# A change to a kernel

A Trainium2 kernel in raw Bass for eight cores. Each change is traced through the code before it is run; then its result is given, and at the end why.

## The inputs

From the reference program:

~~~python
kernel_name = 'mk_decoder_preln_d1_seqx_r8_8889a7'
~~~

The reference program's inputs, by name, type and shape, before any split over the cores:

~~~text
x: float32 [8, 256, 256]
ctx_2048: float32 [8, 1601, 256]
L0_attn_Wq: float32 [256, 2048]
L0_attn_Wk: float32 [256, 512]
L0_attn_Wv: float32 [256, 512]
L0_attn_Wo: float32 [2048, 256]
L0_xattn_q_w: float32 [256, 256]
L0_xattn_q_b: float32 [256]
L0_xattn_k_w: float32 [256, 256]
L0_xattn_k_b: float32 [256]
L0_xattn_v_w: float32 [256, 256]
L0_xattn_v_b: float32 [256]
L0_xattn_k_img_w: float32 [256, 256]
L0_xattn_k_img_b: float32 [256]
L0_xattn_v_img_w: float32 [256, 256]
L0_xattn_v_img_b: float32 [256]
L0_xattn_o_w: float32 [256, 256]
L0_xattn_o_b: float32 [256]
L0_xattn_norm_q_w: float32 [256]
L0_xattn_norm_k_w: float32 [256]
L0_xattn_norm_k_img_w: float32 [256]
L0_ffn_Wr: float32 [256, 8]
L0_ffn_Wg: float32 [8, 256, 256]
L0_ffn_Wu: float32 [8, 256, 256]
L0_ffn_Wd: float32 [8, 256, 256]
~~~

## The kernel

This version passes the check below. Parts that the changes do not touch are left out, as marked.

~~~python
import concourse.bass as bass
from concourse import mybir
from contextlib import ExitStack
F32 = mybir.dt.float32
BF16 = mybir.dt.bfloat16
F32R = mybir.dt.float32r
I32 = mybir.dt.int32
ALU = mybir.AluOpType
ACT = mybir.ActivationFunctionType
X_AXIS = mybir.AxisListType.X
P = 128
CORES, S, D = 8, 256, 256
NT = S // P
FT = D // P
LN_EPS, RMS_EPS = 1e-5, 1e-6
HQ, HKV, HD, WIN = 16, 4, 128, 64
NBLK = S // WIN
NSTEP = NBLK * 2
P_RING = 4
NH, XD = 16, 16
N_TXT, N_IMG = 1344, 257
NKEY = N_TXT + N_IMG
KT_TILES = -(-NKEY // P)
LAST = NKEY - (KT_TILES - 1) * P
MIX = N_TXT // P
HALF = N_TXT - MIX * P
NG = 4
HH = NH // 2
PHASES = [(0, 0), (1, 0), (0, 1), (1, 1)]
NPH = len(PHASES)
XSTEP = NPH * KT_TILES
PARTS = [(0, 0), (1, 0), (2, 0), (0, 1), (1, 1), (0, 2), (1, 2)]
QSLOT = [(0, 3), (3, 5), (5, 7)]
NPART = len(PARTS)
KROWS = XD * NPART
XROWS = KROWS + 2
MAXN = N_TXT // 3
MAX_CHUNKS = [(0, MAXN), (MAXN, MAXN), (2 * MAXN, MAXN), (N_TXT, N_IMG)]
NCHK = len(MAX_CHUNKS)
NO_SCORE = -3e38
XP_RING = 3
KW_RING = 3
CHUNKS = [(0, 2), (2, 4), (4, 6), (6, 8), (8, 10), (10, 11), (11, 13)]
NCH = len(CHUNKS)
NORM_BATCHES = [(0, 6), (6, 13)]
VW = XD + 1
E, F = 8, 256
W_RING = 4
W_RAW = 2
NEWTON = 3
def kinds_of(t):
    return [(0, 0, P)] if t < MIX else [(0, 0, HALF), (1, HALF, P)] if t == MIX else [(1, 0, key_count(t))]
def chunk_of(t):
    return next((j, t - t0) for j, (t0, t1) in enumerate(CHUNKS) if t0 <= t < t1)
def v_slots(t):
    return (t,) if t < MIX else (MIX, MIX + 1) if t == MIX else (t + 1,)
def key_count(t):
    return LAST if t == KT_TILES - 1 else P
def chunk_keys(j):
    return CHUNKS[j][0] * P, min(CHUNKS[j][1] * P, NKEY)
def key_kinds(j):
    k0, k1 = chunk_keys(j)
    return [(w, max(k0, a), min(k1, b)) for w, a, b in ((0, 0, N_TXT), (1, N_TXT, NKEY)) if max(k0, a) < min(k1, b)]
COPIED = [(0, 2, 3, 5, 6), (3,), (3,), (3,)]
COPIES = [(ph, h) for ph in range(NPH) for h in COPIED[ph]]
def maxima(ph):
    out, behind = [], []
    for h in range(HH):
        units = [("mx", ph, h, c) for c in range(NCHK)]
        out += units[:2] + behind + units[2:]
        behind = [("hm", ph, h)] if h in COPIED[ph] else []
    return out + behind
FRONT = [(("ak", 0), 0), (("ak", 1), 1), (("aq", 0), 1), (("aq", 1), 1), (("ak", 2), 1), (("ak", 3), 2), (("vt", 0), 1), (("vt", 1), 0),
         (("aq", 2), 1), (("aq", 3), 2), (("aq", 4), 1), (("kind",), 0), (("aq", 5), 1), (("aq", 6), 0), (("aq", 7), 0)]
class Context:
    def __init__(self):
        self.made, self.squared = 0, 0
        self.after = [(6, g) for g in ([("kr", 0)], [], [("sc", 0)], [("kt", 0), ("sc", 1), ("ks", 0)],
                                       [("kp", 0), ("kt", 1), ("sc", 2), ("ks", 1)], [("kp", 1), ("kt", 2), ("ks", 2)])]
        self.after += [(13, g) for g in ([("kr", 1), ("kp", 2)], [], [("sc", 3)], [("kt", 3), ("sc", 4)],
                                         [("ks", 3), ("kt", 4), ("sc", 5)], [("ks", 4), ("kt", 5), ("kp", 3), ("sc", 6)],
                                         [("ks", 5), ("kt", 6), ("kp", 4)], [("ks", 6), ("kp", 5)],
                                         [("kp", 6), ("krow",)] + [("kd", g) for g in range(NG)])]
    def product(self):
        t = self.made
        self.made += 1
        j, i = chunk_of(t)
        last = t + 1 == CHUNKS[j][1]
        return [("kv", t)] + self.squares(t) + ([("ct", j + 2)] if last and j + 2 < NCH else [])
    def squares(self, until):
        out = [("sq", t) for t in range(self.squared, until)]
        self.squared = until
        return out
    def next(self):
        if not self.after or self.after[0][0] > self.made:
            return []
        need, group = self.after.pop(0)
        return (self.squares(need) if self.squared < need else []) + group
def schedule():
    context = Context()
    ev = [("ln",), ("ct", 0)] + context.product() + [("xt",), ("ct", 1)]
# ... lines 102 to 106 left out
    def some(n):
        return [early.pop(0) for _ in range(min(n, len(early)))]
    behind = {3: [("o", 0, 0), ("o", 0, 1)], 4: [("o", 0, 2), ("o", 0, 3), ("x1", 0)], 5: [("xa", 0), ("xT", 0)], 6: [("q", 0), ("qsq", 0)],
              7: [("qr", 0)]}
    for i in range(-2, NSTEP):
# ... lines 112 to 114 left out
        ev += [("e", i + 1)] if 0 <= i + 1 < NSTEP else []
        ev += [("t", i)] if i >= 0 else []
        ev += [("v", i - 1)] if i >= 1 and i != 4 else []
        ev += context.next() + behind.get(i, [])
    while context.after:
        ev += context.next()
    ev += [("o", 1, 0), ("o", 1, 1), ("v", NSTEP - 1), ("qx", 0, 0), ("qx", 0, 1)]
    ev += [("o", 1, 2), ("qx", 0, 2), ("qx", 0, 3)] + some(8) + [("o", 1, 3)] + some(4) + [("x1", 1)]
    ev += some(5) + [("xa", 1)] + some(2) + [("xT", 1)] + some(2) + [("q", 1), ("qsq", 1)]
    ev += some(len(early)) + [("mred", 0), ("mpost", 0), ("qr", 1), ("wd", 0), ("wd", 1), ("wrd",), ("xb", 0), ("xb", 1)]
    mid = {s: [] for s in range(XSTEP)}
    end = {s: [] for s in range(XSTEP + 1)}
    for ph in range(1, NPH):
        s0, s1 = max(0, KT_TILES * (ph - 1) - 3), KT_TILES * ph - 3
        units = maxima(ph)
        for i, e in enumerate(units):
            at, part = divmod(i * (s1 - s0) * 3 // len(units), 3)
            (mid if part == 0 else end)[s0 + at].append(e)
        end[s1 - 1] += [("mred", ph)]
        end[s1] += [("mpost", ph)]
    for at, steps in ((2, [("qx", 1, 0), ("qx", 1, 1)]), (4, [("qx", 1, 2), ("qx", 1, 3)])):
        end[at] += steps
    for ph in range(NPH - 1):
        mid[KT_TILES * (ph + 1) + 2] += [("otr", ph)]
    for at, steps in ((30, [("atr", 0)]), (32, [("oproj", 0)]), (33, [("ln3", 0)]), (35, [("cT", 0)])):
        end[at] += steps
    for e, at in ((0, 14), (1, 24), (2, 32), (3, 40)):
        end[at] += [("ws", e), ("wd", e + W_RAW)]
    end[45] += [("wr",)]
    for s in range(XSTEP):
        ev += [("st", s)] + mid[s]
        if s:
            ev += [("pv", s - 1)]
        if s and s % KT_TILES == 0:
            ev += [("oev", s // KT_TILES - 1)]
        ev += end[s]
    ev += [("pv", XSTEP - 1), ("oev", NPH - 1), ("otr", NPH - 1), ("atr", 1), ("oproj", 1), ("ln3", 1), ("cT", 1)]
    for e in range(E + 1):
        if e < E:
            ev += [("gu", e)]
        if e == 0:
            ev += [("router",)]
        if e:
            ev += [("dn", e - 1)]
        if e < E:
            ev += [("hi", e)] + ([("gates",)] if e == 0 else [])
        if e and e - 1 + W_RING < E:
            ev += [("ws", e - 1 + W_RING)]
            if e - 1 + W_RING + W_RAW < E:
                ev += [("wd", e - 1 + W_RING + W_RAW)]
    return ev
SCHEDULE = schedule()
MISC1 = dict.fromkeys(("ct", "kv", "kt", "xT", "q", "qx", "mx", "mpost"), (6, 7))
MISC3 = dict.fromkeys(("mx", "mpost", "xT", "q", "qx", "otr", "atr", "oproj", "cT"), (4, 5, 7))
BANKS = [MISC1 | dict.fromkeys(("xt", "ak", "aq", "vt", "v"), (4, 5)) | {"s": (0, 1), "t": (2, 3)},
         MISC1 | {"v": (4,), "o": (5,), "s": (0, 1), "t": (2, 3), "mx": (0, 1, 2, 3)},
         MISC3 | {"st": (0, 2), "gu": (0, 2), "router": (7,), "dn": (4, 5)}]
O_BANK = 6
def bank_uses():
    used, turn, place, stretch, before = [0] * 8, {}, {}, 0, None
    for e in SCHEDULE:
        if e[0] == ("o", "st")[min(stretch, 1)] and stretch < 2:
            stretch, turn = stretch + 1, {}
            before = list(used)
        e = e[:2] if e[0] == "o" else e
        banks = BANKS[stretch].get(e[0])
        if banks and e not in place:
            k = turn.get(banks, 0)
            turn[banks] = k + 1
# ... lines 184 to 187 left out
PLACE, USED_BEFORE = bank_uses()
def decoder_layer(nc, a, out):
    ctx = ExitStack()
    with ctx:
        def sb(name, shape, dt=F32, stack=ctx):
            return stack.enter_context(nc.sbuf_tensor(name, shape, dt))
        def sem(name):
            return ctx.enter_context(nc.semaphore(name))
        X = sb("X", [P, NT, D])
        ident = sb("ident", [P, P])
        identb = sb("identb", [P, P], BF16)
        stats = sb("stats", [P, NT, 6])
        meanvar = sb("meanvar", [P, NT, 2])
        rstd = sb("rstd", [P, NT])
        newton_v = sb("newton_v", [P, KT_TILES])
        newton_h = sb("newton_h", [P, KT_TILES])
        newton_t = sb("newton_t", [P, KT_TILES])
        newton_y = sb("newton_y", [P, KT_TILES], I32)
        pool_newton = [sb(f"pool_newton_{n}", [P, KT_TILES]) for n in "vt"]
        minus_half = sb("minus_half", [P, KT_TILES])
        xo_w = sb("xo_w", [P, FT, D])
        xo_b = sb("xo_b", [P, D])
        Vc = sb("Vc", [P, KT_TILES + 1, NH, VW])
        ks01_made = sb("ks01_made", [P, 4 * NKEY])
        ks23_wq = sb("ks23_wq", [P, 4 * NKEY])
        KS = [m[:, :].bitcast(BF16).rearrange("p (g h n) -> p g h n", g=2, h=4) for m in (ks01_made, ks23_wq)]
        QS = sb("QS", [P, NG, 4, S], BF16)
        xq_w = sb("xq_w", [P, FT, D])
        xq_b = sb("xq_b", [P, D])
        norm_q = sb("norm_q", [P, D])
        xn = sb("xn", [P, NT, D])
        qraw = sb("qraw", [P, NT, D])
        qres = xn
        qparts = sb("qparts", [P, NT, NH, NPART, XD], BF16)
        sumsq_q = sb("sumsq_q", [P, NT])
        q_rstd = sb("q_rstd", [P, NT])
        xmax = sb("xmax", [P, NPH, HH, NCHK])
        mtop = sb("mtop", [P, 2, HH])
        mneg = sb("mneg", [P, 2 * HH])
        mT = sb("mT", [2 * HH, P], BF16)
        junk = sb("junk", [P, D])
        with ExitStack() as sa:
            XT = sb("XT", [P, FT, S], stack=sa)
            xT = XT
            made = ks01_made
            at = [k * FT * 2 * D for k in range(6)]
            xkv_w = [made[:, at[i]:at[i + 1]].rearrange("p (f n) -> p f n", f=FT) for i in range(2)]
            ctxT = made[:, at[2]:at[3]].rearrange("p (r f n) -> p r f n", r=2, f=FT)
            xkv_b = [made[:, at[3] + 2 * D * i:at[3] + 2 * D * (i + 1)] for i in range(2)]
            wk = made[:, at[4]:at[5]].rearrange("p (f n) -> p f n", f=FT)
            XN = made[:, at[5]:at[5] + NT * D].rearrange("p (t n) -> p t n", t=NT)
            maskf = made[:, at[5] + NT * D:at[5] + NT * D + 3 * P].rearrange("p (m n) -> p m n", m=3)
# ... lines 240 to 243 left out
            VT = wv_vt[:, FT * HKV * HD:].rearrange("p (h n) -> p h n", h=HKV)
            kw = wv_vt[:, 0:KW_RING * FT * 2 * P].rearrange("p (r f n) -> p r f n", r=KW_RING, f=FT)
            wo = sb("wo", [P, HQ, D], stack=sa)
            QT = sb("QT", [P, NBLK, HQ, WIN], stack=sa)
            KT = sb("KT", [P, HKV, S], stack=sa)
            V = sb("V", [P, 3, HKV * HD], stack=sa)
            PA = sb("PA", [P, P_RING, 512], stack=sa)
            PT = sb("PT", [P, 2, 512], stack=sa)
            OT = sb("OT", [P, HQ, S], stack=sa)
# ... lines 253 to 257 left out
            norm_k = sb("norm_k", [P, 2, FT], stack=sa)
            ctxk = sb("ctxk", [P, KT_TILES, D], stack=sa)
            kindf = OT[0:2, :, :].rearrange("p h n -> p (h n)")[:, 0:NKEY]
            kind = qparts[0:2, :, :, :, :].rearrange("p u h i d -> p (u h i d)")[:, 0:NKEY]
            sumsq = sb("sumsq", [P, KT_TILES], stack=sa)
            k_rstd = sb("k_rstd", [P, KT_TILES], stack=sa)
        with ExitStack() as sc:
            attnT = sb("attnT", [P, FT, S], stack=sc)
            XN3 = sb("XN3", [P, NT, D], stack=sc)
            XT3 = sb("XT3", [P, 2, FT, S], F32R, stack=sc)
            silu = sb("silu", [P, 2, FT * S], stack=sc)
            hf = sb("hf", [P, 2, FT * S], stack=sc)
            hT = sb("hT", [P, 2, 2, FT, S], F32R, stack=sc)
            PX = sb("PX", [P, XP_RING, 2, 512], stack=sc)
            Osb = sb("Osb", [P, 2, S], stack=sc)
            copied = sb("copied", [P, 2, NCHK - 1, MAXN], BF16, stack=sc)
            attn = sb("attn", [P, NT, D], stack=sc)
            oinv = sb("oinv", [P, 2, 2, 4], stack=sc)
            otmp = sb("otmp", [P, 2, 2, 64], stack=sc)
            wr = sb("wr", [P, FT, E], stack=sc)
            wrp = sb("wrp", [P, 2, FT, E], F32R, stack=sc)
            tri = sb("tri", [P, E, E], stack=sc)
            w3 = sb("w3", [P, W_RAW, 3, FT, F], stack=sc)
            w3p = sb("w3p", [P, W_RING, 2, 3, FT, F], F32R, stack=sc)
            logit = sb("logit", [P, NT, E], stack=sc)
            prob = sb("prob", [P, NT, E], stack=sc)
            beats = sb("beats", [P, NT, E, E], stack=sc)
            ties = sb("ties", [P, NT, E, E], stack=sc)
            rank = sb("rank", [P, NT, E], stack=sc)
            gate = sb("gate", [P, NT, E], stack=sc)
            top = sb("top", [P, NT], stack=sc)
            topsum = sb("topsum", [P, NT], stack=sc)
        psum = ctx.enter_context(nc.psum_tensor("psum", [P, 8, 512], F32))
        bank = [psum[:, b, :] for b in range(8)]
        bank_full = [sem(f"bank_full{b}") for b in range(8)]
        bank_free = [sem(f"bank_free{b}") for b in range(8)]
        chain, pool_chain = sem("chain"), sem("pool_chain")
        load_x, load_ident, load_mask = sem("load_x"), sem("load_ident"), sem("load_mask")
        load_k, load_v, load_o = sem("load_k"), sem("load_v"), sem("load_o")
        load_q = [sem(f"load_q{q}") for q in range(4)]
        load_kind, load_norm, load_xq, load_xo = sem("load_kind"), sem("load_norm"), sem("load_xq"), sem("load_xo")
        load_xkv = [sem("load_xkv_txt"), sem("load_xkv_img")]
        ctx_loaded = [sem(f"ctx_loaded{i}") for i in range(4)]
        const_ready = sem("const_ready")
        sums_cleared = sem("sums_cleared")
        v_init = sem("v_init")
        kind_cast, kind_rows = sem("kind_cast"), sem("kind_rows")
        xn_ready = sem("xn_ready")
        a_negmax, a_norm = sem("a_negmax"), sem("a_norm")
        sq_done, k_root, k_scaled = sem("sq_done"), sem("k_root"), sem("k_scaled")
        k_first, k_second, k_split = sem("k_first"), sem("k_second"), sem("k_split")
        ks_loaded = [sem(f"ks_loaded{g}") for g in range(NG)]
        b_xn, x_biased = sem("b_xn"), sem("x_biased")
        b_stats, b_root, q_root = sem("b_stats"), sem("b_root"), sem("q_root")
        qsq_done, q_parts, q_copied = sem("qsq_done"), sem("q_parts"), sem("q_copied")
        copied_part, copied_max = sem("copied_part"), sem("copied_max")
        mneg_ready, m_rows = sem("mneg_ready"), sem("m_rows")
        pv_done, o_evac, attn_part = sem("pv_done"), sem("o_evac"), sem("attn_part")
        load_w = [sem(f"load_w{i}") for i in range(W_RAW)]
        load_r, wr_split = sem("load_r"), sem("wr_split")
        w_hi, w_lo = sem("w_hi"), sem("w_lo")
        c_xn, c_xhi, c_shift, c_exp = sem("c_xn"), sem("c_xhi"), sem("c_shift"), sem("c_exp")
        c_silu, c_hhi, c_hlo = sem("c_silu"), sem("c_hhi"), sem("c_hlo")
        stored = sem("stored")
        block = ctx.enter_context(nc.Block())
        def wait_full(eng, *e):
            b, n = PLACE[e]
            eng.wait_ge(bank_full[b], n + 1)
        def wait_read(eng, *e):
            b, n = PLACE[e]
            eng.wait_ge(bank_free[b], n + 1)
        def wait_all_read(eng, steps):
            last = {}
            for e in steps:
                b, n = PLACE[e]
                last[b] = max(last.get(b, 0), n + 1)
            for b, n in sorted(last.items()):
                eng.wait_ge(bank_free[b], n)
        def link_on(eng, semaphore):
            count = [0]
            def link(ins):
                count[0] += 1
                ins.then_inc(semaphore, 1)
                eng.wait_ge(semaphore, count[0])
            return link
        @block.sync
        def _(sp):
            def load_heads(w, n, h0, h1, done):
                sp.dma_start(w[:, :, h0 * HD:h1 * HD],
                             a[n][:, h0 * HD:h1 * HD].rearrange("(f p) n -> p f n", p=P)).then_inc(done, 16)
            def wt(name):
                return a[name].rearrange("(f p) n -> p f n", p=P)
            c_ = a["ctx"]
            def load_text(t0, t1, done):
                sp.dma_start(ctxk[:, t0:t1, :], c_[N_IMG + t0 * P:N_IMG + t1 * P, :].rearrange("(t p) d -> p t d", p=P)).then_inc(done, 16)
# ... lines 353 to 355 left out
            def load_kv(i, s):
                sp.dma_start(xkv_w[i][:, :, 0:D], wt(f"wT_k{s}")).then_inc(load_xkv[i], 16)
                sp.dma_start(xkv_w[i][:, :, D:2 * D], wt(f"wT_v{s}")).then_inc(load_xkv[i], 16)
                sp.dma_start(xkv_b[i][:, 0:D], a[f"L0_xattn_k{s}_b"].partition_broadcast(P)).then_inc(load_xkv[i], 16)
                sp.dma_start(xkv_b[i][:, D:2 * D], a[f"L0_xattn_v{s}_b"].partition_broadcast(P)).then_inc(load_xkv[i], 16)
# ... lines 361 to 366 left out
            load_kv(1, "_img")
            sp.dma_start(ctxk[0:HALF, MIX, :], c_[N_IMG + MIX * P:NKEY, :]).then_inc(ctx_loaded[3], 16)
            sp.dma_start(ctxk[HALF:P, MIX, :], c_[0:P - HALF, :]).then_inc(ctx_loaded[3], 16)
            sp.dma_start(ctxk[:, MIX + 1, :], c_[P - HALF:2 * P - HALF, :]).then_inc(ctx_loaded[3], 16)
# ... lines 371 to 386 left out
            for e in SCHEDULE:
                kind_, arg = e[0], e[1:]
                if kind_ == "krow":
                    sp.wait_ge(kind_cast, 1)
                    wait_all_read(sp, [("kv", t) for t in range(KT_TILES)])
                    wait_all_read(sp, [("ak", k) for k in range(2)])
                    sp.wait_ge(k_split, NCH)
                    for half in range(2):
                        sp.dma_start(KS[half][KROWS:XROWS, :, :, :].rearrange("p g h n -> p (g h) n"),
                                     kind.unsqueeze(1).to_broadcast([2, NH // 2, NKEY])).then_inc(kind_rows, 16)
                elif kind_ == "kd":
                    g = arg[0]
# ... lines 399 to 409 left out
                elif kind_ == "wd":
# ... lines 411 to 415 left out
                    if ex >= W_RAW:
                        sp.wait_ge(w_lo, ex - W_RAW + 1)
                    for j, n in enumerate(("L0_ffn_Wg", "L0_ffn_Wu", "L0_ffn_Wd")):
                        sp.dma_start(w3[:, ex % W_RAW, j, :, :], a[n][ex].rearrange("(f p) n -> p f n", p=P)).then_inc(load_w[ex % W_RAW], 16)
            wait_read(sp, "dn", E - 1)
            sp.dma_start(out.rearrange("(t p) d -> p t d", p=P), X[:, :, :]).then_inc(stored, 16)
            sp.wait_ge(stored, 16)
        @block.tensor
        def _(pe):
            def product(dst, stationary, moving, first, last):
                for k, (s_, m_) in enumerate(((0, 0), (0, 1), (1, 0))):
                    mm = pe.matmul(dst, stationary(s_), moving(m_), start=first and k == 0, stop=last and k == 2)
                return mm
            def project(dst, w, head):
                for f in range(FT):
                    mm = pe.matmul(dst, w[:, f, head * HD:(head + 1) * HD], XT[:, f, :], start=(f == 0), stop=(f == FT - 1))
                return mm
            pe.wait_ge(load_ident, 16)
            OBv = bank[O_BANK].rearrange("p (k q) -> p k q", k=2)
            for e in SCHEDULE:
# ... lines 436 to 448 left out
                elif kind_ == "ak":
                    k = arg[0]
                    if k == 0:
                        wait_read(pe, "xt")
                    pe.wait_ge(load_k if k < 2 else load_v, 16)
                    for u in range(2):
                        mm = project(dst[:, u * S:(u + 1) * S], wk if k < 2 else wv, 2 * (k % 2) + u)
# ... lines 456 to 513 left out
                elif kind_ == "ct":
                    j = arg[0]
                    pe.wait_ge(ctx_loaded[(0, 1, 2, 2, 2, 3, 3)[j]], 64 if j >= 5 else 16)
                    for f in range(FT):
                        for i, t in enumerate(range(*CHUNKS[j])):
# ... lines 519 to 591 left out
                elif kind_ == "pv":
# ... lines 593 to 596 left out
                    if s == 0:
                        pe.wait_ge(bank_free[O_BANK], USED_BEFORE[O_BANK])
                        wait_all_read(pe, [("kv", k) for k in range(KT_TILES)])
                    if t == 0 and ph:
                        pe.wait_ge(o_evac, ph)
                    wait_read(pe, "st", s)
                    for v in v_slots(t):
                        for h in range(HH):
# ... lines 605 to 623 left out
                elif kind_ == "oproj":
                    u = arg[0]
                    pe.wait_ge(load_xo, 32)
                    wait_read(pe, "atr", u)
                    for f in range(FT):
                        mm = pe.matmul(dst[:, 0:D], attnT[:, f, u * P:(u + 1) * P], xo_w[:, f, :], start=(f == 0), stop=(f == FT - 1))
                    mm.then_inc(done, 1)
                elif kind_ == "cT":
                    u = arg[0]
                    pe.wait_ge(c_xn, u + 1)
                    for f in range(FT):
                        mm = pe.transpose(dst[:, f * P:(f + 1) * P], XN3[:, u, f * P:(f + 1) * P], ident[:, :])
                    mm.then_inc(done, 1)
                elif kind_ == "router":
                    pe.wait_ge(wr_split, 2)
                    for t in range(NT):
                        for f in range(FT):
                            mm = product(dst[:, t * E:(t + 1) * E], lambda p: XT3[:, p, f, t * P:(t + 1) * P],
                                         lambda p: wrp[:, p, f, :], f == 0, f == FT - 1)
                    mm.then_inc(done, 1)
                elif kind_ == "gu":
                    ex = arg[0]
                    if ex == 0:
                        wait_all_read(pe, [("cT", u) for u in range(NT)])
                    pe.wait_ge(w_lo, ex + 1)
                    for j in range(2):
                        for m in range(FT):
                            for f in range(FT):
                                mm = product(bank[b + j][:, m * S:(m + 1) * S], lambda p: w3p[:, ex % W_RING, p, j, f, m * P:(m + 1) * P],
                                             lambda p: XT3[:, p, f, :], f == 0, f == FT - 1)
                    mm.then_inc(done, 1)
                elif kind_ == "dn":
                    ex = arg[0]
                    pe.wait_ge(c_hlo, ex + 1)
                    for t in range(NT):
                        for m in range(FT):
                            mm = product(dst[:, t * D:(t + 1) * D], lambda p: hT[:, ex % 2, p, m, t * P:(t + 1) * P],
                                         lambda p: w3p[:, ex % W_RING, p, 2, m, :], m == 0, m == FT - 1)
                    mm.then_inc(done, 1)
        @block.scalar
        def _(act):
            act.wait_ge(sums_cleared, 2)
            for e in SCHEDULE:
                kind_, arg = e[0], e[1:]
                if e in PLACE:
                    b, n = PLACE[e]
                    src, done = bank[b], bank_free[b]
                    src_f = src.rearrange("p (f n) -> p f n", f=FT)
                if kind_ == "xt":
                    wait_full(act, *e)
                    act.activation(XT[:, :, :], src_f, ACT.Copy).then_inc(done, 1)
                elif kind_ == "kind":
                    act.wait_ge(load_kind, 16)
                    act.activation(kind, kindf, ACT.Copy).then_inc(kind_cast, 1)
                elif kind_ == "aq":
                    k = arg[0]
                    wait_full(act, *e)
                    act.activation(QT[:, :, 2 * k:2 * k + 2, :].rearrange("p b h q -> p h b q"),
                                   src.rearrange("p (h b q) -> p h b q", h=2, b=NBLK), ACT.Copy).then_inc(done, 1)
                elif kind_ == "e":
                    i = arg[0]
                    b, n = PLACE["s", i]
                    src, done = bank[b], bank_free[b]
                    act.wait_ge(a_negmax, i + 1)
                    if i >= P_RING:
                        wait_full(act, "t", i - P_RING)
                    for q in range(4):
                        ins = act.activation(PA[:, i % P_RING, q * P:(q + 1) * P], src[:, q * P:(q + 1) * P], ACT.Exp,
                                             bias=negmax[:, i % P_RING, q:q + 1], scale=1.0 / HD,
                                             accum_out=rowsum[:, i % P_RING, q:q + 1])
                    ins.then_inc(done, 1)
                elif kind_ == "t":
                    i = arg[0]
                    wait_full(act, *e)
                    if i >= 2:
                        wait_full(act, "v", i - 2)
                    act.activation(PT[:, i % 2, :], src, ACT.Copy).then_inc(done, 1)
                elif kind_ == "ct":
                    k0, k1 = chunk_keys(arg[0])
                    wait_full(act, *e)
                    act.activation(ctxT[:, arg[0] % 2, :, 0:k1 - k0], src_f[:, :, 0:k1 - k0], ACT.Copy).then_inc(done, 1)
                elif kind_ == "sq":
                    t = arg[0]
# ... lines 707 to 711 left out
                elif kind_ == "kt":
# ... lines 713 to 717 left out
                    for w, s0, s1 in key_kinds(j):
                        for f in range(FT):
                            part = src_f[:, f, s0 - k0:s1 - k0]
                            ins = act.activation(kp[:, 0, f, s0:s1], part, ACT.Copy, scale=norm_k[:, w, f:f + 1])
                    ins.then_inc(k_first, 1)
                elif kind_ == "kp":
                    j = arg[0]
                    k0, k1 = chunk_keys(j)
                    wait_read(act, "kt", j)
                    act.activation(kp[:, 1, :, k0:k1], kw[:, j % KW_RING, :, 0:k1 - k0], ACT.Copy).then_inc(k_second, 1)
                elif kind_ == "xT":
                    u = arg[0]
                    wait_full(act, *e)
                    act.activation(xT[:, :, u * P:(u + 1) * P], src[:, 0:D].rearrange("p (f n) -> p f n", f=FT), ACT.Copy).then_inc(done, 1)
                elif kind_ == "qsq":
                    u = arg[0]
                    wait_read(act, "q", u)
                    if u == 0:
                        act.wait_ge(sq_done, KT_TILES)
                    else:
                        act.wait_ge(qsq_done, u)
                    act.activation(junk[:, :], qraw[:, u, :], ACT.Square, accum_out=sumsq_q[:, u:u + 1]).then_inc(qsq_done, 1)
                elif kind_ == "qr":
                    u = arg[0]
                    for i, (s0, s1) in enumerate(QSLOT):
                        act.wait_ge(q_parts, 3 * u + i + 1)
                        act.activation(qparts[:, u, :, s0 + 1:s1, :],
                                       qparts[:, u, :, s0:s0 + 1, :].to_broadcast([P, NH, s1 - s0 - 1, XD]), ACT.Copy).then_inc(q_copied, 1)
                elif kind_ == "qx":
                    u, g = arg
                    wait_full(act, *e)
                    act.activation(QS[0:KROWS, g, :, u * P:(u + 1) * P], src[0:KROWS, :].rearrange("p (h n) -> p h n", h=4),
                                   ACT.Copy).then_inc(done, 1)
                elif kind_ == "mx" and arg[:2] in COPIES and arg[2] < NCHK - 1:
                    i = COPIES.index(arg[:2])
                    wait_full(act, *e)
                    if i >= 2:
                        act.wait_ge(copied_max, i - 1)
                    act.activation(copied[:, i % 2, arg[2], :], src[:, 0:MAXN], ACT.Copy).then_inc(done, 1)
                elif kind_ == "st":
                    s = arg[0]
                    kn = key_count(s % KT_TILES)
                    wait_full(act, *e)
                    if s >= XP_RING:
                        act.wait_ge(pv_done, s - XP_RING + 1)
                    act.activation(PX[0:kn, s % XP_RING, :, :], psum[0:kn, b:b + 2, :], ACT.Exp, scale=float(XD) ** -0.5).then_inc(done, 1)
                elif kind_ == "oev":
                    g = arg[0]
                    act.wait_ge(pv_done, KT_TILES * (g + 1))
                    if g:
                        wait_full(act, "otr", g - 1)
                    act.activation(Osb[:, :, :], bank[O_BANK].rearrange("p (k q) -> p k q", k=2), ACT.Copy).then_inc(o_evac, 1)
                elif kind_ == "atr":
                    wait_full(act, *e)
                    act.activation(attnT[:, :, arg[0] * P:(arg[0] + 1) * P], src[:, 0:D].rearrange("p (f n) -> p f n", f=FT), ACT.Copy).then_inc(done, 1)
                elif kind_ == "wr":
                    act.wait_ge(load_r, 32)
                    act.activation(wrp[:, 0, :, :], wr[:, :, :], ACT.Copy).then_inc(wr_split, 1)
                elif kind_ == "ws" and arg[0] >= W_RING:
                    ex = arg[0]
                    act.wait_ge(load_w[ex % W_RAW], 48 * (ex // W_RAW + 1))
                    wait_full(act, "dn", ex - W_RING)
                    act.activation(w3p[:, ex % W_RING, 0, :, :, :], w3[:, ex % W_RAW, :, :, :], ACT.Copy).then_inc(w_hi, 1)
                elif kind_ == "cT":
                    wait_full(act, *e)
                    act.activation(XT3[:, 0, :, arg[0] * P:(arg[0] + 1) * P], src[:, 0:D].rearrange("p (f n) -> p f n", f=FT), ACT.Copy).then_inc(c_xhi, 1)
                elif kind_ == "router":
                    act.wait_ge(c_shift, 1)
                    act.activation(prob[:, :, :], logit[:, :, :], ACT.Exp).then_inc(c_exp, 1)
                elif kind_ == "gu":
                    ex = arg[0]
                    wait_full(act, *e)
                    act.activation(silu[:, ex % 2, :], bank[b], ACT.Silu).then_inc(c_silu, 1)
                elif kind_ == "hi":
                    ex = arg[0]
                    wait_read(act, "gu", ex)
                    if ex >= 2:
                        wait_full(act, "dn", ex - 2)
                    act.activation(hT[:, ex % 2, 0, :, :], hf[:, ex % 2, :].rearrange("p (m n) -> p m n", m=FT), ACT.Copy).then_inc(c_hhi, 1)
        @block.vector
        def _(dve):
# ... lines 799 to 816 left out
            def layer_norm(tiles, dst):
                t0, t1 = tiles[0], tiles[-1] + 1
                for t in tiles:
                    ins = dve.bn_stats(stats[:, t, :], X[:, t, :])
                link(ins)
                for t in tiles:
                    ins = dve.bn_aggr(meanvar[:, t, :], stats[:, t, :])
                link(ins)
                inverse_root(meanvar[:, t0:t1, 1], 1.0, LN_EPS, len(tiles), rstd[:, t0:t1])
                for t in tiles:
                    ins = dve.tensor_scalar(dst[:, t, :], X[:, t, :], meanvar[:, t, 0:1], rstd[:, t:t + 1], ALU.subtract, ALU.mult)
                return ins
# ... lines 829 to 831 left out
            for e in SCHEDULE:
# ... lines 833 to 855 left out
                elif kind_ == "n":
# ... lines 857 to 859 left out
                    pv = PA[:, r, :].rearrange("p (q k) -> p q k", q=4)
                    dve.tensor_tensor(pv, pv, rowinv[:, r, :].unsqueeze(2).to_broadcast([P, 4, P]), ALU.mult).then_inc(a_norm, 1)
                elif kind_ == "v":
                    blk, j = divmod(arg[0], 2)
# ... lines 864 to 873 left out
                elif kind_ == "kv":
# ... lines 875 to 880 left out
                    for v, (i, r0, r1) in zip(v_slots(t), kinds_of(t)):
                        dve.tensor_tensor(ctxk[r0:r1, t, :], src[r0:r1, 0:D], xkv_b[i][r0:r1, 0:D], ALU.add)
                        ins = dve.tensor_tensor(Vc[r0:r1, v, :, 0:XD], src[r0:r1, D:2 * D].rearrange("p (h d) -> p h d", d=XD),
                                                xkv_b[i][r0:r1, D:2 * D].rearrange("p (h d) -> p h d", d=XD), ALU.add)
                    ins.then_inc(done, 1)
                elif kind_ == "sc":
                    t0, t1 = CHUNKS[arg[0]]
                    dve.wait_ge(k_root, 1 + next(i for i, (_, until) in enumerate(NORM_BATCHES) if t1 <= until))
                    for t in range(t0, t1):
                        kn = key_count(t)
                        ins = dve.tensor_scalar(ctxk[0:kn, t, :], ctxk[0:kn, t, :], k_rstd[0:kn, t:t + 1], None, ALU.mult)
                    ins.then_inc(k_scaled, 1)
                elif kind_ == "ks":
                    j = arg[0]
# ... lines 895 to 901 left out
                    for w, s0, s1 in key_kinds(j):
                        for f in range(FT):
                            ins = dve.scalar_tensor_tensor(out=kw[:, j % KW_RING, f, s0 - k0:s1 - k0], in0=src_f[:, f, s0 - k0:s1 - k0],
                                                           scalar=norm_k[:, w, f:f + 1], in1=kp[:, 0, f, s0:s1], op0=ALU.mult, op1=ALU.subtract)
                    ins.then_inc(done, 1)
                elif kind_ == "x1":
                    u = arg[0]
# ... lines 909 to 911 left out
                elif kind_ == "xa":
                    u = arg[0]
                    dve.wait_ge(b_root, u + 1)
                    dve.tensor_scalar(xn[:, u, :], X[:, u, :], meanvar[:, u, 0:1], rstd[:, u:u + 1], ALU.subtract, ALU.mult).then_inc(b_xn, 1)
                elif kind_ == "q":
                    u = arg[0]
                    wait_full(dve, *e)
                    dve.tensor_tensor(qraw[:, u, :], src[:, 0:D], xq_b[:, :], ALU.add).then_inc(done, 1)
                elif kind_ == "qr":
# ... lines 921 to 933 left out
                    dve.wait_ge(q_parts, 3 * u + 2)
                    dve.tensor_tensor(part[2], res, part[1], ALU.subtract).then_inc(q_parts, 1)
                elif kind_ == "mx":
                    ph, h, c = arg
# ... lines 938 to 959 left out
                elif kind_ == "otr":
# ... lines 961 to 964 left out
                    for kd in range(2):
                        ins = dve.tensor_tensor(otmp[:, kd, :, :].rearrange("p g (h d) -> p g h d", h=4), ov[:, kd, :, :, 0:XD],
                                                oinv[:, kd, :, :].unsqueeze(3).to_broadcast([P, 2, 4, XD]), ALU.mult)
                    ins.then_inc(done, 1)
                    wait_read(dve, *e)
                    dve.tensor_tensor(attn[:, qt, P * half:P * (half + 1)], otmp[:, 0, :, :].rearrange("p g n -> p (g n)"),
# ... lines 971 to 976 left out
                elif kind_ == "ln3":
                    wait_read(dve, "oproj", arg[0])
                    layer_norm([arg[0]], XN3).then_inc(c_xn, 1)
                elif kind_ == "cT":
                    u = arg[0]
                    dve.wait_ge(c_xhi, u + 1)
                    dve.tensor_tensor(XT3[:, 1, :, u * P:(u + 1) * P], src[:, 0:D].rearrange("p (f n) -> p f n", f=FT),
                                      XT3[:, 0, :, u * P:(u + 1) * P].bitcast(F32), ALU.subtract).then_inc(done, 1)
                elif kind_ == "router":
                    wait_full(dve, *e)
                    lv = src[:, 0:NT * E].rearrange("p (t e) -> p t e", e=E)
                    link(dve.tensor_reduce(top[:, :], lv, X_AXIS, ALU.max))
                    dve.tensor_tensor(logit[:, :, :], lv, top[:, :].unsqueeze(2).to_broadcast([P, NT, E]), ALU.subtract).then_inc(c_shift, 1)
                elif kind_ == "gates":
                    dve.wait_ge(c_exp, 1)
# ... lines 992 to 1004 left out
                elif kind_ == "gu":
                    ex = arg[0]
                    dve.wait_ge(c_silu, ex + 1)
                    if ex >= 2:
                        dve.wait_ge(c_hlo, ex - 1)
                    dve.tensor_tensor(hf[:, ex % 2, :], silu[:, ex % 2, :], bank[b + 1], ALU.mult).then_inc(done, 1)
                elif kind_ == "hi":
                    ex = arg[0]
                    dve.wait_ge(c_hhi, ex + 1)
                    dve.tensor_tensor(hT[:, ex % 2, 1, :, :], hf[:, ex % 2, :].rearrange("p (m n) -> p m n", m=FT),
                                      hT[:, ex % 2, 0, :, :].bitcast(F32), ALU.subtract).then_inc(c_hlo, 1)
                elif kind_ == "dn":
                    ex = arg[0]
                    wait_full(dve, *e)
                    if ex:
                        wait_read(dve, "dn", ex - 1)
                    for t in range(NT):
                        ins = dve.scalar_tensor_tensor(out=X[:, t, :], in0=src[:, t * D:(t + 1) * D], scalar=gate[:, t, ex:ex + 1],
                                                       in1=X[:, t, :], op0=ALU.mult, op1=ALU.add)
                    ins.then_inc(done, 1)
        @block.gpsimd
        def _(pool):
            link = link_on(pool, pool_chain)
            def inverse_root(src, scale, eps, y):
                n = y.shape[1]
                v, t = (k[:, 0:n] for k in pool_newton)
                link(pool.tensor_scalar(v, src, scale, eps, ALU.mult, ALU.add))
                link(pool.tensor_tensor(y, v, minus_half[:, 0:n], ALU.pow))
                link(pool.tensor_tensor(t, y, y, ALU.mult))
                link(pool.tensor_tensor(t, t, v, ALU.mult))
                link(pool.tensor_scalar(t, t, -0.5, 1.5, ALU.mult, ALU.add))
                return pool.tensor_tensor(y, y, t, ALU.mult)
            link(pool.memset(minus_half[:, :], -0.5))
            pool.memset(Vc[:, :, :, :], 1.0).then_inc(v_init, 1)
            pool.wait_ge(v_init, 1)
            pool.memset(Vc[HALF:P, MIX, :, :], 0.0).then_inc(v_init, 1)
            pool.wait_ge(v_init, 2)
            pool.memset(Vc[0:HALF, MIX + 1, :, :], 0.0).then_inc(v_init, 1)
            pool.wait_ge(load_ident, 16)
            pool.wait_ge(load_mask, 16)
            pool.tensor_copy(identb[:, :], ident[:, :])
            for m in range(4):
                ins = pool.tensor_copy(mask[:, :, m, :], maskf[:, :, :])
            ins.then_inc(const_ready, 1)
            for e in SCHEDULE:
                kind_, arg = e[0], e[1:]
                if kind_ == "kr":
                    t0, t1 = NORM_BATCHES[arg[0]]
                    pool.wait_ge(sq_done, t1)
                    inverse_root(sumsq[:, t0:t1], 1.0 / D, RMS_EPS, k_rstd[:, t0:t1]).then_inc(k_root, 1)
                elif kind_ == "x1":
                    u = arg[0]
                    pool.wait_ge(b_stats, u + 1)
                    inverse_root(meanvar[:, u, 1:2], 1.0, LN_EPS, rstd[:, u:u + 1]).then_inc(b_root, 1)
                elif kind_ == "qsq":
                    u = arg[0]
                    pool.wait_ge(qsq_done, u + 1)
                    inverse_root(sumsq_q[:, u:u + 1], 1.0 / D, RMS_EPS, q_rstd[:, u:u + 1]).then_inc(q_root, 1)
                elif kind_ == "kp":
                    j = arg[0]
                    k0, k1 = chunk_keys(j)
                    pool.wait_ge(k_second, j + 1)
                    pool.tensor_tensor(kp[:, 2, :, k0:k1], kw[:, j % KW_RING, :, 0:k1 - k0], kp[:, 1, :, k0:k1], ALU.subtract).then_inc(k_split, 1)
                elif kind_ == "xb":
                    u = arg[0]
                    pool.wait_ge(b_xn, u + 1)
                    pool.wait_ge(load_xo, 32)
                    pool.tensor_tensor(X[:, u, :], X[:, u, :], xo_b[:, :], ALU.add).then_inc(x_biased, 1)
                elif kind_ == "wr":
                    pool.wait_ge(wr_split, 1)
                    pool.tensor_tensor(wrp[:, 1, :, :], wr[:, :, :], wrp[:, 0, :, :].bitcast(F32), ALU.subtract).then_inc(wr_split, 1)
                elif kind_ == "ws":
                    ex = arg[0]
                    if ex < W_RING:
                        pool.wait_ge(load_w[ex % W_RAW], 48 * (ex // W_RAW + 1))
                        pool.tensor_copy(w3p[:, ex % W_RING, 0, :, :, :], w3[:, ex % W_RAW, :, :, :]).then_inc(w_hi, 1)
                    pool.wait_ge(w_hi, ex + 1)
                    pool.tensor_tensor(w3p[:, ex % W_RING, 1, :, :, :], w3[:, ex % W_RAW, :, :, :],
                                       w3p[:, ex % W_RING, 0, :, :, :].bitcast(F32), ALU.subtract).then_inc(w_lo, 1)
def kernel(**inputs):
    import numpy as _np
    import concourse.bacc as _bacc
    from concourse.bass_utils import run_bass_kernel_spmd as _run
    def constants():
        r = _np.arange(P)[:, None] % WIN
        k = _np.arange(P)[None, :]
        own = (k < WIN) & (k <= r)
        std = (k >= r + 1) & (k <= r + WIN)
        swap = ((k < WIN) & (k <= r)) | ((k >= WIN) & (k - WIN >= r + 1))
        mask = _np.stack([_np.where(m, 0.0, -1e30) for m in (own, std, swap)], 1).astype(_np.float32)
        tri = _np.broadcast_to(_np.tril(_np.ones((E, E), _np.float32), -1), (P, E, E))
        kinds = _np.zeros((2, NKEY), _np.float32)
        kinds[0, :N_TXT] = 1.0
        kinds[1, N_TXT:] = 1.0
        return {"c_ident": _np.eye(P, dtype=_np.float32), "c_mask": mask, "c_tri": _np.ascontiguousarray(tri), "c_kind": kinds}
    data = {n: _np.asarray(v) for n, v in inputs.items()}
    for n in ("k_w", "k_b", "k_img_w", "k_img_b", "norm_k_w", "norm_k_img_w"):
        v = data[f"L0_xattn_{n}"]
        data[f"L0_xattn_{n}"] = v.reshape(NG, 4, XD, -1).transpose(0, 2, 1, 3).reshape(v.shape)
    for n in ("q", "k", "v", "k_img", "v_img", "o"):
        data[f"wT_{n}"] = data.pop(f"L0_xattn_{n}_w").T
    x, context = data.pop("x"), data.pop("ctx_2048")
    data.update(constants())
    shared = {n: _np.ascontiguousarray(v) for n, v in data.items()}
    in_maps = []
    for c in range(CORES):
        core = dict(shared, x=_np.ascontiguousarray(x[c]), ctx=_np.ascontiguousarray(context[c]))
        in_maps.append({f"in_{n}": v for n, v in core.items()})
    nc = _bacc.Bacc("TRN2", target_bir_lowering=False, num_devices=1)
    aps = {n[3:]: nc.dram_tensor(n, v.shape, mybir.dt.from_np(v.dtype), kind="ExternalInput").ap() for n, v in in_maps[0].items()}
    out = nc.dram_tensor("out_x", (S, D), F32, kind="ExternalOutput").ap()
    decoder_layer(nc, aps, out)
    r = _run(nc, in_maps, core_ids=list(range(CORES)))
    return _np.stack([r.results[c]["out_x"] for c in range(CORES)])
~~~

## The check

Each version is built for the chip and then run in the instruction-level simulator with its race detector on. The run must end, and the outputs must be finite and agree with the reference within bounds. A version can fail by a data race, a semaphore race, a deadlock, NaN or inf, wrong values, a read of memory that it has not written, or a refusal by the build. The simulator fills memory that was never written with NaN and refuses most reads of bytes that still belong to an earlier tile.

## Change 1, to the kernel above

~~~diff
--- before.py
+++ after.py
@@ -45,7 +45,7 @@
 NORM_BATCHES = [(0, 6), (6, 13)]
 VW = XD + 1
 E, F = 8, 256
-W_RING = 4
+W_OWN = 4
 W_RAW = 2
 NEWTON = 3
 def kinds_of(t):
@@ -138,7 +138,7 @@
         mid[KT_TILES * (ph + 1) + 2] += [("otr", ph)]
     for at, steps in ((30, [("atr", 0)]), (32, [("oproj", 0)]), (33, [("ln3", 0)]), (35, [("cT", 0)])):
         end[at] += steps
-    for e, at in ((0, 14), (1, 24), (2, 32), (3, 40)):
+    for e, at in ((0, 9), (1, 17), (2, 25), (3, 33), (4, 40), (5, 45)):
         end[at] += [("ws", e), ("wd", e + W_RAW)]
     end[45] += [("wr",)]
     for s in range(XSTEP):
@@ -148,7 +148,7 @@
         if s and s % KT_TILES == 0:
             ev += [("oev", s // KT_TILES - 1)]
         ev += end[s]
-    ev += [("pv", XSTEP - 1), ("oev", NPH - 1), ("otr", NPH - 1), ("atr", 1), ("oproj", 1), ("ln3", 1), ("cT", 1)]
+    ev += [("pv", XSTEP - 1), ("oev", NPH - 1), ("ws", 6), ("otr", NPH - 1), ("atr", 1), ("ws", 7), ("oproj", 1), ("ln3", 1), ("cT", 1)]
     for e in range(E + 1):
         if e < E:
             ev += [("gu", e)]
@@ -158,10 +158,6 @@
             ev += [("dn", e - 1)]
         if e < E:
             ev += [("hi", e)] + ([("gates",)] if e == 0 else [])
-        if e and e - 1 + W_RING < E:
-            ev += [("ws", e - 1 + W_RING)]
-            if e - 1 + W_RING + W_RAW < E:
-                ev += [("wd", e - 1 + W_RING + W_RAW)]
     return ev
 SCHEDULE = schedule()
 MISC1 = dict.fromkeys(("ct", "kv", "kt", "xT", "q", "qx", "mx", "mpost"), (6, 7))
@@ -208,8 +204,13 @@
         xo_w = sb("xo_w", [P, FT, D])
         xo_b = sb("xo_b", [P, D])
         Vc = sb("Vc", [P, KT_TILES + 1, NH, VW])
-        ks01_made = sb("ks01_made", [P, 4 * NKEY])
-        ks23_wq = sb("ks23_wq", [P, 4 * NKEY])
+        with ExitStack() as sk:
+            ks01_made = sb("ks01_made", [P, 4 * NKEY], stack=sk)
+            ks23_wq = sb("ks23_wq", [P, 4 * NKEY], stack=sk)
+        w3p = []
+        for i in range(2):
+            w3p += [sb(f"w3p{W_OWN + 2 * i + k}", [P, 2, 3, FT, F], F32R) for k in range(2)]
+            sb(f"w3p_rest{i}", [P, 4 * NKEY - 4 * 3 * FT * F])
         KS = [m[:, :].bitcast(BF16).rearrange("p (g h n) -> p g h n", g=2, h=4) for m in (ks01_made, ks23_wq)]
         QS = sb("QS", [P, NG, 4, S], BF16)
         xq_w = sb("xq_w", [P, FT, D])
@@ -278,7 +279,7 @@
             wrp = sb("wrp", [P, 2, FT, E], F32R, stack=sc)
             tri = sb("tri", [P, E, E], stack=sc)
             w3 = sb("w3", [P, W_RAW, 3, FT, F], stack=sc)
-            w3p = sb("w3p", [P, W_RING, 2, 3, FT, F], F32R, stack=sc)
+            w3p = [sb(f"w3p{k}", [P, 2, 3, FT, F], F32R, stack=sc) for k in range(W_OWN)] + w3p
             logit = sb("logit", [P, NT, E], stack=sc)
             prob = sb("prob", [P, NT, E], stack=sc)
             beats = sb("beats", [P, NT, E, E], stack=sc)
@@ -649,7 +650,7 @@
                     for j in range(2):
                         for m in range(FT):
                             for f in range(FT):
-                                mm = product(bank[b + j][:, m * S:(m + 1) * S], lambda p: w3p[:, ex % W_RING, p, j, f, m * P:(m + 1) * P],
+                                mm = product(bank[b + j][:, m * S:(m + 1) * S], lambda p: w3p[ex][:, p, j, f, m * P:(m + 1) * P],
                                              lambda p: XT3[:, p, f, :], f == 0, f == FT - 1)
                     mm.then_inc(done, 1)
                 elif kind_ == "dn":
@@ -658,7 +659,7 @@
                     for t in range(NT):
                         for m in range(FT):
                             mm = product(dst[:, t * D:(t + 1) * D], lambda p: hT[:, ex % 2, p, m, t * P:(t + 1) * P],
-                                         lambda p: w3p[:, ex % W_RING, p, 2, m, :], m == 0, m == FT - 1)
+                                         lambda p: w3p[ex][:, p, 2, m, :], m == 0, m == FT - 1)
                     mm.then_inc(done, 1)
         @block.scalar
         def _(act):
@@ -773,11 +774,11 @@
                 elif kind_ == "wr":
                     act.wait_ge(load_r, 32)
                     act.activation(wrp[:, 0, :, :], wr[:, :, :], ACT.Copy).then_inc(wr_split, 1)
-                elif kind_ == "ws" and arg[0] >= W_RING:
+                elif kind_ == "ws" and arg[0] >= W_OWN + 2:
                     ex = arg[0]
                     act.wait_ge(load_w[ex % W_RAW], 48 * (ex // W_RAW + 1))
-                    wait_full(act, "dn", ex - W_RING)
-                    act.activation(w3p[:, ex % W_RING, 0, :, :, :], w3[:, ex % W_RAW, :, :, :], ACT.Copy).then_inc(w_hi, 1)
+                    wait_full(act, "st", XSTEP - 1)
+                    act.activation(w3p[ex][:, 0, :, :, :], w3[:, ex % W_RAW, :, :, :], ACT.Copy).then_inc(w_hi, 1)
                 elif kind_ == "cT":
                     wait_full(act, *e)
                     act.activation(XT3[:, 0, :, arg[0] * P:(arg[0] + 1) * P], src[:, 0:D].rearrange("p (f n) -> p f n", f=FT), ACT.Copy).then_inc(c_xhi, 1)
@@ -1075,12 +1076,16 @@
                     pool.tensor_tensor(wrp[:, 1, :, :], wr[:, :, :], wrp[:, 0, :, :].bitcast(F32), ALU.subtract).then_inc(wr_split, 1)
                 elif kind_ == "ws":
                     ex = arg[0]
-                    if ex < W_RING:
+                    if ex < W_OWN + 2:
                         pool.wait_ge(load_w[ex % W_RAW], 48 * (ex // W_RAW + 1))
-                        pool.tensor_copy(w3p[:, ex % W_RING, 0, :, :, :], w3[:, ex % W_RAW, :, :, :]).then_inc(w_hi, 1)
+                        if ex >= W_OWN:
+                            wait_full(pool, "st", KT_TILES * (NPH - 1) - 1)
+                        pool.tensor_copy(w3p[ex][:, 0, :, :, :], w3[:, ex % W_RAW, :, :, :]).then_inc(w_hi, 1)
                     pool.wait_ge(w_hi, ex + 1)
-                    pool.tensor_tensor(w3p[:, ex % W_RING, 1, :, :, :], w3[:, ex % W_RAW, :, :, :],
-                                       w3p[:, ex % W_RING, 0, :, :, :].bitcast(F32), ALU.subtract).then_inc(w_lo, 1)
+                    for j in range(3):
+                        ins = pool.tensor_tensor(w3p[ex][:, 1, j, :, :], w3[:, ex % W_RAW, j, :, :],
+                                                 w3p[ex][:, 0, j, :, :].bitcast(F32), ALU.subtract)
+                    ins.then_inc(w_lo, 1)
 def kernel(**inputs):
     import numpy as _np
     import concourse.bacc as _bacc
~~~

### Trace

1. Hunks in order.
 - `W_RING` becomes `W_OWN`.
 - `ws`/`wd` events move to `end[9,17,25,33,40,45]`.
 - `ws 6` and `ws 7` move into the tail after `oev 3`; the per-expert `ws`/`wd` block in the FFN loop goes.
 - `ks01_made` and `ks23_wq` are allocated in a closed stack `sk`; `w3p4..7` plus two rest tensors are allocated behind them on `ctx`.
 - `w3p` becomes a list of eight, four of them in `sc`.
 - `gu` and `dn` index `w3p[ex]`.
 - The scalar `ws` serves experts 6 and 7 and waits on `st 51`, not on `dn`.
 - The pool `ws` makes the high part for 0..5, waiting on `st 38` for 4 and 5; the low part is split into three instructions with one `w_lo` increment. `w_hi` now has its handover at expert 6.

2. Space and overlay. `ks01_made` is 4 * 1601 * 4 = 25616 bytes. A `w3p` entry is 2 * 3 * 2 * 256 * 4 = 12288 bytes. Two of them plus the rest, (6404 - 6144) * 4 = 1040, give 25616. So `w3p4,5` cover `ks01_made`, `w3p6,7` cover `ks23_wq`, and later tensors keep their places. In `sc`, four entries of 12288 equal the old 49152. Names 0..7 are distinct. There is no growth.

3. Who still reads KS[0] when `w3p4` is written? `PHASES` is (0,0),(1,0),(0,1),(1,1), and `atr 0` at `end[30]` follows `otr 0` (mid 15) and `otr 1` (mid 28), so the first number is the half and phases 0 and 1 share the query tile. Half 0 is last used in phase 2, steps 26..38. The wait is `KT_TILES * (NPH - 1) - 1` = 38. Maxima for phase 2 are placed in steps 10..22, ahead of `st 38` on TensorE, whose matmuls complete in program order according to the Trainium skill (TensorE: Matmul & The Clock Gate). The `st` and `mx` operand lines are left out, so the half they name is inferred from the schedule. The wait on `st 38` closes this.

4. KS[1] under `w3p6,7`: the last reader is `st 51`, and the scalar engine has `wait_full(act, "st", XSTEP - 1)` with XSTEP = 52. Maxima for phase 3 end by about step 36. The low half written by the pool follows `w_hi >= 7`, which needs that scalar instruction. This memory is ordered.

5. Older tenants of the same bytes (`ctxT`, `wk`, `xkv_b`, `XN`, wq) cover partitions up to 127, while KS uses only 114 rows. `krow` waits on all `kv` reads and the reads of `ak 0` and `ak 1` before its DMAs. The `kd` DMA lines are left out, but the same instructions touch both partition ranges, so the visible chain covers the upper rows too.

6. Earlier `ws 0..3`: `ws 0` moves from `end[14]` to `end[9]`. The pool has no other event between those points, and its wait is still `load_w`, behind the same `wd` waits on sync. The ordering does not depend on the position.

7. Deadlock? `wd ex` waits `w_lo >= ex - 1`. `wd 2` needs 1 (ws 0, end 9), `wd 5` needs 4 (ws 3, end 33), `wd 6` needs 5 (ws 4, end 40), `wd 7` needs 6 (ws 5, end 45). Loads in slot 0 are experts 0, 2, 4, 6, giving 48 * 4 = 192, and `ws 6` waits 48 * (6 // 2 + 1) = 192. `ws 7` waits 192 in slot 1. TensorE's `st` steps wait on no weights in the printed lines, so no cycle appears. Each waited load precedes its consumer.

8. Low part in three instructions, increment on the last. Each slice is `[P, FT, F]` on all three operands. The Trainium skill (GPSIMD Engine Reference) says each Q7 core serves its own 16 partitions of every instruction and takes N+1 after finishing its share of N, so the last completion covers the first two. All operands are in SBUF, legal for the pool.

9. `w_hi`: can another increment meet a pool wait? The pool does, for ex = 0..5, `tensor_copy(...).then_inc(w_hi, 1)` and then `pool.wait_ge(w_hi, ex + 1)`. For ex = 0 the value goes to 1 and the wait is 1; for ex = 3, 4 and 4. For ex = 5 the copy should bring 5 to 6 and the wait is 6. The scalar engine adds its first increment in `ws 6`. Its waits are `load_w[0] >= 192` and `bank_full` for `st 51`.

10. What orders that scalar increment after the pool's copy of expert 5? `load_w[0] = 192` needs `wd 6`, which needs `w_lo >= 5`, which is `ws 4` finished. It says nothing of `ws 5`. `st 51` is reached through scores and the scalar exp reads, with no wait on pool weight work in the printed lines. `oev 3` waits on `pv_done` only. So with `w_hi = 5`, the scalar copy of expert 6 may raise it to 6 while the pool copy of expert 5 is still running, and `wait_ge(w_hi, 6)` passes on the wrong increment.

11. Did the old handover have the same gap? There `ws 4` on scalar waited for `dn 0` full. TensorE issues `gu 0, router, gu 1, dn 0`, and `router` has `pe.wait_ge(wr_split, 2)`. The second `wr_split` increment comes from the pool's `wr` at `end[45]`, after `ws 3` at 40 and after its `wait_ge(w_hi, 4)`. That chain ordered the handover. The new code drops the `dn` wait, and `ws 6` comes before `router`. The scalar's own `wr` makes the first `wr_split` increment and waits only on `load_r`. Nothing replaces the chain.

12. `ws 7` by contrast needs `load_w[1] >= 192`, hence `wd 7`, hence `w_lo >= 6`, so it follows all of `ws 5`. The wait `w_hi >= 7` needs six pool increments and scalar's first, since scalar is FIFO. Only the wait at 6 is exposed.

13. Remaining places: `gu ex` waits `w_lo >= ex + 1`, covering both halves. `w3` slot 0 is refilled for expert 6 only after `w_lo >= 5`. No reader of `w3p` is without a wait.

14. Weighing. The memory overlay and the counts hold. The fault is the `w_hi` wait at 6, which pool's sixth or scalar's first increment can meet. In many timings the pool finishes `ws 5` well before `st 51`, so values would likely be right, but the happens-before relation is missing on every schedule and a race detector is expected to report it. The forecast is a semaphore race on `w_hi`.

Verdict before the run: it fails with a semaphore race (chance of passing: 14 in 100).

### Result

The version failed with a semaphore race.

~~~text
SemaphoreRace: Activation (I-2755) increments semaphore 175:w_hi from 6 to 7 and is not ordered after Pool (I-3665)'s wait for it >= 6, which can be met by Pool (I-3663) (incremented it to 6) and also by this update: on hardware the wait may pass after either.
~~~

## Trying a fix

Step 10 found it: Activation I-2755 is the high copy of `ws 6`, I-3663 is Pool's copy of expert 5, and I-3665 carries the wait for 6. The repair must place the scalar increment after Pool's six; a `w_hi` wait before the copy does so.

~~~diff
--- before.py
+++ after.py
@@ -779,4 +779,5 @@
                     act.wait_ge(load_w[ex % W_RAW], 48 * (ex // W_RAW + 1))
                     wait_full(act, "st", XSTEP - 1)
+                    act.wait_ge(w_hi, ex)
                     act.activation(w3p[ex][:, 0, :, :, :], w3[:, ex % W_RAW, :, :, :], ACT.Copy).then_inc(w_hi, 1)
                 elif kind_ == "cT":
~~~

Before `ws 6` only Pool raises `w_hi`, so the scalar wait for 6 needs all six of its copies, and the increment to 7 follows everything that Pool's wait counted. For `ws 7` the wait for 7 counts the scalar engine's own earlier increment. Pool's copy of expert 5 needs `st 38` and its load, neither of which waits for `ws 6`, so no cycle appears. The main risk is an overlay race that this report hid. Chance of passing: 86 in 100.

The patched version passed the check.

The run confirms that the added wait removes the reported race and that no other fault shows in the simulator; the patched version was not run on a chip. The patch cures the fault. It gives up the overlap of scalar's `ws 6` copy with Pool's expert 5 copy. For `ws 7` it closes nothing that was open. "The repair must place" holds while both engines share `w_hi` and Pool learns only from its wait for 6 on it, not from a drain before that wait, that its copy of expert 5 is done. `act.wait_ge(w_lo, 6)` there would also serve.

## Why change 1 failed

For a wait for at least a count, a further increment is safe when it is ordered after the wait, or after the increments that the wait counted. Scalar's first one was ordered after neither. Before the change, the `router` chain put it behind Pool's last wait on its own copies.

Chip harm is unclear. An early pass lets Pool read its own fresh copy, on the same cores, and the skill page warns only of different cores.

The trace in hindsight. The forecast was right, and for the real cause. Steps 9 and 10 decided it, and step 11 rightly recovers the old chain through `wr_split`.

Step 10 is false in one place: "`oev 3` waits on `pv_done` only". For g = 3 the code also runs `wait_full(act, "otr", g - 1)`, that is `otr 2`. No printed line ties that to Pool's `ws 5`.

The sizes, the `load_w` counts of 192 and the wait at 38 recount correctly. Step 3's choice of half, step 5's `kd` chain and step 10's path to `st 51` rest partly on left-out lines. The pass of the patched version supports the overlay in the simulator.

To carry over. When a wait is replaced or events move at a point where one semaphore's increments pass from one engine to another, check that the new engine's first increment is still ordered after each wait that is meant to pass without it, or after the increments which that wait counts. A load count that proves an earlier expert finished does not prove this.
